# A change to a kernel

A Trainium2 kernel in raw Bass. Each change is traced through the code before it is run; then its result is given, and at the end why.

## The inputs

The reference program's inputs, by name, type and shape:

~~~text
L0_attn_x: float32 [2, 1024, 128]
L0_attn_Wq: float32 [128, 128]
L0_attn_bq: float32 [128]
L0_attn_Wk: float32 [128, 1024]
L0_attn_bk: float32 [1024]
L0_attn_Wv: float32 [128, 1024]
L0_attn_bv: float32 [1024]
L0_attn_Wo: float32 [1024, 128]
L0_attn_bo: float32 [128]
L0_attn_Wc: float32 [8, 64]
L0_ffn_group_centroids: float32 [8, 128]
L0_ffn_expert_centroids: float32 [32, 128]
L0_ffn_bias: float32 [32]
L0_ffn_wg: float32 [32, 128, 256]
L0_ffn_wu: float32 [32, 128, 256]
L0_ffn_wd: float32 [32, 256, 128]
L0_ffn_sg: float32 [128, 256]
L0_ffn_su: float32 [128, 256]
L0_ffn_sd: float32 [256, 128]
~~~

## The kernel

This version passes the check below. Parts that the changes do not touch are left out, as marked.

~~~python
from contextlib import ExitStack
import concourse.bass as bass
from concourse import mybir
F32 = mybir.dt.float32
F32R = mybir.dt.float32r
BF16 = mybir.dt.bfloat16
U32 = mybir.dt.uint32
I32 = mybir.dt.int32
ALU = mybir.AluOpType
ACT = mybir.ActivationFunctionType
AX = mybir.AxisListType
P = 128
B, T, D = 2, 1024, 128
NT = B * T // P
HT = T // P
# ... lines 16 to 18 left out
HID = 256
HC = HID // P
# ... lines 21 to 26 left out
DX = D + 8
X_TOK, X_EXP = D, D + 1
RES = K * B * T
LAYER = 2 * RES
NH, LAT, HD = 16, 64, 8
HG = 4
# ... lines 33 to 39 stand in the diff
LN_PART = {(0, 0): 0, (0, 1): 1, (1, None): 2, (2, 0): 3, (2, 1): 4, (3, None): 5, (4, None): 6, (5, 0): 7, (5, 1): 8}
LN_LAST = ((0, HT - 2), (HT - 2, HT))
C_ID, C_TRI, C_CS, C_ONE, C_I8, C_I32 = 0, 128, 256, 384, 512, 520
C_SQ, C_LQ, C_SK, C_LK, C_S2, C_L2, C_EPS = 552, 553, 554, 555, 556, 557, 558
C_TOK, C_EID, C_K, C_N = 560, 576, 581, 585
ROUTES = [(0, 0, HT // 2), (0, HT // 2, HT), (1, 0, HT), (0, 0, HT), (1, 0, HT - 2), (1, HT - 2, HT)]
# ... lines 46 to 48 left out
TC = 256
NCH = T // TC
VISITS = [(0, g, tuple(range(NCH))) for g in range(NG)] + [(1, g, tuple(range(NCH - 1))) for g in range(NG - 1)] +\
    [(1, NG - 1, tuple(range(NCH)))] + [(1, g, (NCH - 1,)) for g in range(NG - 2, -1, -1)]
STEPS = [(v, c, j, p) for v, (b, g, chunks) in enumerate(VISITS) for c in chunks for j in range(2 * c + 1, -1, -1) for p in range(2)]
UNITS = [(v, c) for v, (b, g, chunks) in enumerate(VISITS) for c in chunks]
FIRST = [min(n for n, s in enumerate(STEPS) if s[0] == v) for v in range(len(VISITS))]
HALF = min(n for n, s in enumerate(STEPS) if VISITS[s[0]][0] == 1)
UNIT_FIRST = [min(n for n, s in enumerate(STEPS) if s[:2] == unit) for unit in UNITS]
UNIT_STEP = [max(n for n, s in enumerate(STEPS) if s[:2] == unit) for unit in UNITS]
UNIT_OF = [UNITS.index(s[:2]) for s in STEPS]
DIAG = [n for n, (v, c, j, p) in enumerate(STEPS) if j >= 2 * c]
U_LAST = len(UNITS) - 1
LOADED = [v for v in range(len(VISITS)) if v < 2 or VISITS[v][:2] != VISITS[v - 2][:2]]
LAG = 3
V_LN1, V_X, V_J, V_ROUTE, V_C = 1, 2, 3, NG, NG + 1
COMB_STEPS = (20, 24, 28, 32)
V_LAST = len(VISITS) - 1
TAIL = len(STEPS) + 1000
# ... lines 68 to 71 left out
SCAT_LAST = list(range(S_COUNT + 3, len(STEPS) + 5))
def steps_of(b):
    return range(HALF) if b == 0 else range(HALF, len(STEPS))
def step_width(n):
    v, c, j, p = STEPS[n]
    return P if j == 2 * c + 1 else TC
def row_items(v):
    items = []
    for U, (vu, c) in enumerate(UNITS):
        if vu == v:
            pieces = [("R", i, k, min(TC, (i + 1) * P - k * TC), hp, (i, k, hp) == (2 * c + 1, c, 1))
# ... lines 83 to 92 left out
    for at, h in ((30, 0), (6, 1)):
        if v == V_X + h:
            items[at:at] = [("J", 1, q, h) for q in range(2)]
# ... lines 96 to 101 left out
N_EARLY = PLAIN.index((0, ("T", 1))) + 1
def row_steps():
    steps, end = [-1] * N_EARLY, 0
    for v, visit in enumerate(VISITS):
        mine = [k for k, (vk, item) in enumerate(PLAIN) if vk == v and k >= N_EARLY]
        last = max(UNIT_FIRST[U] for U, (vu, c) in enumerate(UNITS) if vu == v) - 2
        begin = 0 if v == 0 else max(end, FIRST[v - 1] + 4)
        steps += [begin + i * (last - begin) // len(mine) for i in range(len(mine))]
        end = last
    for U, unit in enumerate(UNITS):
        assert U < 2 or steps[PLAIN.index((unit[0], ("T", U)))] < UNIT_FIRST[U]
    assert steps == sorted(steps)
    return steps
ROWS = sorted([(step, 0, k, *PLAIN[k]) for k, step in enumerate(row_steps())] +
              [(step, 1, k, V_LAST, item) for k, (step, item) in enumerate(EXTRA)])
ROW_STEP = [row[0] for row in ROWS]
ROW_ITEMS = [row[3:] for row in ROWS]
ROW_NUMBER = {item if item[0] != "R" else (v, item): k for k, (v, item) in enumerate(ROW_ITEMS)}
LAST_ROWS = [k for k, step in enumerate(ROW_STEP) if step == TAIL]
def rows_at(step):
    return [k for k, s in enumerate(ROW_STEP) if s == step]
EVAC, RECIP, SCALE_AT, DRAIN = LAG + 1, LAG + 5, LAG + 10, 16
def units_at(step, delay, b):
    return [U for U, s in enumerate(UNIT_STEP) if s + delay == step and VISITS[UNITS[U][0]][0] == b]
LAST = [(0, 1), (1, 3), (3, 6), (6, 8)]
# ... lines 127 to 134 stand in the diff
    xbuf = nc.dram_tensor("xbuf", [SLOTS, DX], F32).ap()
    ybuf = nc.dram_tensor("ybuf", [RES, D], F32).ap()
    qkbuf = nc.dram_tensor("qkbuf", [B, 2, NH, RW, T], F32).ap()
    x_t = x.rearrange("b (n p) d -> p (b n) d", p=P)
    out_t = out.rearrange("b (n p) d -> p (b n) d", p=P)
    with ExitStack() as ctx:
        def sb(name, shape, dt=F32):
            return ctx.enter_context(nc.sbuf_tensor(name, shape, dt))
        def sem(name):
            return ctx.enter_context(nc.semaphore(name))
        PS = ctx.enter_context(nc.psum_tensor("PS", [P, 8, 512], F32))
        def flat(b0, n):
            return PS[:, b0:b0 + n, :].rearrange("p b n -> p (b n)")
        cst = sb("cst", [P, C_N])
        identb = sb("identb", [P, P], BF16)
        trib = sb("trib", [P, P], BF16)
        onesb = sb("onesb", [P, P], BF16)
        causS = sb("causS", [P, P], BF16)
# ... lines 153 to 187 left out
        sdw = sb("sdw", [P, HC, D])
        yg = sb("yg", [P, HT, K, D])
        wv_in = sb("wv_in", [P, NH * LAT])
# ... lines 191 to 195 left out
        Kz = [sb(f"Kz{i}", [P, HG, T], F32R) for i in range(2)]
        mxp = sb("mxp", [P, HT, NCH, HG])
        mxm = sb("mxm", [P, HT, HG])
        M = sb("M", [P, HT, HG, RW])
        pT = sb("pT", [P, 4, 512])
        wq = sb("wq", [P, NH * HD])
        wk = sb("wk", [P, NH * HD])
        qkb = sb("qkb", [P, 2])
        stage = [[sb(f"stage{i}{a}", [P, 512], F32R) for a in range(2)] for i in range(2)]
        den = [sb(f"den{i}", [P, TC]) for i in range(2)]
        rden = [sb(f"rden{i}", [P, 2, TC]) for i in range(2)]
        wcw = pT[:, 0, 0:2 * P - 2 * HD]
        wcT = wcw[:, P - 2 * HD:P].rearrange("p (a d) -> p a d", a=2)
        wq_in = pT[:, 2, 0:P]
        bq2 = pT[0:2, 2, P:2 * P]
# ... lines 211 to 217 stand in the diff
                v = area[:, at:at + shape]
                views.append(v.rearrange(pattern, **sizes) if pattern else v)
                at += shape
# ... lines 221 to 230 stand in the diff
        hp = area_o[:, 2 * HC * 512:2 * HC * 512 + HC * PAIR].rearrange("p (c n) -> p c n", c=HC)
        xeT0, xeT1 = parts(area_o, 4 * HC * 512, *[(PAIR, None, None)] * 2)
        xeT = [xeT0, xeT1]
        rows = (PAIR, "p (t d) -> p t d", dict(d=D))
        xrows = (PT * DX, "p (t d) -> p t d", dict(d=DX))
        yo0, yo1 = parts(area_o, 4 * HC * 512 + 2 * PAIR, rows, rows)
        yo = [yo0, yo1]
        yh, = parts(area_o, 0, (HT * K * D, "p (t k d) -> p t k d", dict(t=HT, k=K)))
        wkT, = parts(area_o, 0, (NH * LAT, None, None))
        wide = (2 * HID, "p (a n) -> p a n", dict(a=2))
        deep = (2 * HC * D, "p (a c n) -> p a c n", dict(a=2, c=HC))
        wgt0, wgt1, wut0, wut1, wdt0, wdt1, xe0, xe1 = parts(
            area_v, 0, wide, wide, wide, wide, deep, deep, xrows, xrows)
# ... lines 244 to 295 left out
        gath = [sem(f"gath{t}") for t in range(HT)]
        gath_h = [sem(f"gath_h{q}") for q in range(len(LAST))]
        term = sem("term")
        total = sem("total")
        last_x = sem("last_x")
# ... lines 301 to 307 stand in the diff
        qk_out = [sem(f"qk_out{j}") for j in range(2)]
        qk_in = [sem(f"qk_in{j}") for j in range(2)]
        qk_const = sem("qk_const")
        qk_half = sem("qk_half")
        m_ready = sem("m_ready")
        st_ready = sem("st_ready")
        exp_done = sem("exp_done")
        pv_done = sem("pv_done")
        den_ready = sem("den_ready")
        y_free = sem("y_free")
# ... lines 318 to 321 left out
        last_norm = sem("last_norm")
# ... lines 323 to 325 left out
        ident = cst[:, C_ID:C_ID + P]
# ... lines 327 to 329 left out
        def _(sp):
# ... lines 331 to 333 left out
            sp.dma_start(cst[:], consts).then_inc(s_const, 16)
# ... lines 335 to 340 left out
            zt = Kz[0][:].rearrange("p h t -> p (h t)").bitcast(F32)
# ... lines 342 to 352 left out
            for a in range(2):
                sp.dma_start(wcT[a * LAT:(a + 1) * LAT, a, :], WcT).then_inc(s_w, 16)
# ... lines 355 to 359 left out
            for k in range(2):
                sp.dma_start(yb_flat[:, k * HG * T:(k + 1) * HG * T], zt).then_inc(s_filly, 16)
            for b in range(B):
                sp.dma_start(qkbuf[b, 0, :, 0:R0, :], Kz[0][:, 1, :].bitcast(F32)).then_inc(qk_const, 16)
                sp.dma_start(qkbuf[b, 1, :, 2:R0, :], Kz[0][0:(R0 - 2) * NH, 1, :].bitcast(F32)).then_inc(qk_const, 16)
                sp.dma_start(qkbuf[b, 1, :, 0:2, :],
                             rden[0][0:4 * NH].rearrange("p a t -> p (a t)")).then_inc(qk_const, 16)
# ... lines 367 to 406 left out
            def projected(k):
                _, b, q, half = ROW_ITEMS[k][1]
                n = 4 * b + 2 * half + q
                cols = slice(512 * half, 512 * half + 512)
                high, low = stage[n % 2]
                sp.wait_ge(row_done, k + 1)
                for r, part in enumerate((high, high, low) if q == 0 else (high, low, high)):
                    sp.dma_start(qkbuf[b, q, :, R0 + HD * r:R0 + HD * r + HD, cols], part[:].bitcast(F32))\
                        .then_inc(qk_out[n % 2], 16)
            def visit_in(v, cols, arrived):
                b, g, chunks = VISITS[v]
                heads = qkbuf[b, :, HG * g:HG * g + HG, :, cols]
                sp.dma_start(Qx[v % 2][:, cols].bitcast(F32), heads[0].rearrange("h r t -> (h r) t")).then_inc(arrived, 16)
                for hh in range(HG):
                    sp.dma_start(Kz[v % 2][RW * hh:RW * hh + RW, hh, cols].bitcast(F32), heads[1, hh]).then_inc(arrived, 16)
            def spread_sums(U):
# ... lines 423 to 425 left out
                for hh in range(HG):
                    for a in range(2):
                        first = LAT * (hh % 2) + RW * a
                        sp.dma_start(rden[U % 2][first:first + RW, hh // 2, :], den[U % 2][RW * hh:RW * hh + RW, :])\
                            .then_inc(rep_done[U % 2], 16)
            for h in range(2):
# ... lines 432 to 440 left out
                visit_in(0, slice(512 * h, 512 * h + 512), (qk_half, qk_in[0])[h])
            visit_in(1, slice(0, T), qk_in[1])
            for step in range(len(STEPS) + DRAIN):
                for b in range(B):
                    for U in units_at(step, RECIP + 2, b):
                        if U < U_LAST:
                            spread_sums(U)
                for k in rows_at(step):
                    if ROW_ITEMS[k][1][0] == "J":
                        projected(k)
                if step in FIRST[1:-1] and FIRST.index(step) + 1 in LOADED:
                    v = FIRST.index(step) + 1
                    if v == NG:
                        for j in range(2):
                            sp.wait_ge(qk_out[j], 16 * 6 * 2)
                    sp.wait_ge(st_ready, step)
                    visit_in(v, slice(0, T), qk_in[v % 2])
            sp.wait_ge(pv_done, len(STEPS))
            expert_pairs(1)
            for q, (t0, t1) in enumerate(LAST):
# ... lines 461 to 472 left out
        def _(pool):
            def zero_k(k, done):
                nc.gpsimd.memset(Kz[k][:].rearrange("p h t -> p (h t)").bitcast(F32), 0.0).then_inc(done, 1)
# ... lines 476 to 481 left out
            def scatter_one(L, H, t, k):
                for f, route in enumerate(ROUTES):
# ... lines 484 to 488 left out
            def heads(b):
                for N in steps_of(b):
                    for U in units_at(N, SCALE_AT, b):
                        if U < U_LAST:
                            scale(U)
                    scatter_some(N)
                for step in range(steps_of(b)[-1] + 1, steps_of(b)[-1] + 1 + DRAIN):
                    for U in units_at(step, SCALE_AT, b):
                        if U < U_LAST:
                            scale(U)
                    scatter_some(step)
            def scatter_some(step):
                for H, steps in enumerate((SCAT_STEPS, SCAT_LAST)):
                    if step in steps:
                        tk = steps.index(step)
# ... lines 504 to 510 stand in the diff
            def results(L):
                pool.wait_ge(s_filly, 32)
                if L:
                    pool.wait_ge(comb, NT)
                with pool.Fori(0, NPAIR // 2) as it:
                    for j in range(2):
                        for a, tiles in enumerate(((0, 1), (2, 3, 4))):
                            pool.wait_ge(y_sb, it * 4 + (2 * NPAIR * L + 2 * j + a + 3))
                            pool.sem_inc(y_begun, 1)
                            for t in tiles:
                                pool.indirect_dma_start(
                                    ybuf[:, :], bass.IndirectOffsetOnAxis(ap=yidx[:, j, t:t + 1], axis=0),
                                    yo[j][:, t, :], None, bounds_check=RES - 1, oob_is_err=False).then_inc(y_out[j], 16)
            scatter(0, 0, 0, HT)
# ... lines 525 to 531 stand in the diff
                scatter_one(1, 1, tk // K, tk % K)
            results(1)
        @block.scalar
        def _(act):
            act.wait_ge(s_const, 16)
            n_tables = [0]
            def load_table(function):
                nc.scalar.activation(table[:, n_tables[0]:n_tables[0] + 1], cst[0:1, C_ONE:C_ONE + 1], function)
                n_tables[0] += 1
            def ln_std_dev(r, part=None):
                a, b = LN_FIRST[part] if r in (0, 2) else LN_LAST[part] if r == 5 else (0, HT)
                if not part or r == 5:
                    load_table(ACT.Sqrt)
                act.wait_ge(ln_stat, LN_PART[r, part] + 1)
                nc.scalar.activation(std[:, a:b], mv[:, a:b, 1], ACT.Sqrt, bias=cst[:, C_EPS:C_EPS + 1])
# ... lines 547 to 550 left out
            def ln_scaled(r, H, halves=(0, 1)):
                for q in halves:
                    act.wait_ge(xnT_ps, 2 * LN_TURN[r] + q + 1)
                    nc.scalar.activation(xnT[:, H * T + 512 * q:H * T + 512 * q + 512], PS[:, q, :], ACT.Copy)\
                        .then_inc(xnT_ready, 1)
            def gates(f):
                H, a, b = ROUTES[f]
                load_table(ACT.Exp)
                act.wait_ge(gd_ready, f + 1)
                nc.scalar.activation(ge[:, H, a:b], gd[:, H, a:b], ACT.Exp).then_inc(ge_ready, 1)
# ... lines 561 to 564 left out
            def silu_rows(L, q):
                for c in range(HC):
# ... lines 567 to 586 left out
            def turned(L, it, j):
                act.wait_ge(xeT_ps, it * 2 + (NPAIR * L + j + 1))
                nc.scalar.activation(xeT[j][:], flat(0, 2)[:, 0:PAIR], ACT.Copy).then_inc(xeT_sb, 1)
            def pair(L, it, j):
                for a in range(2):
                    for c in range(HC):
# ... lines 593 to 596 left out
                    turned(L, it + j, 1 - j)
            def high_part(k):
                _, b, q, half = ROW_ITEMS[k][1]
                n = 4 * b + 2 * half + q
                act.wait_ge(row_ps, k + 1)
# ... lines 602 to 629 stand in the diff
                for j in tiles:
                    if b and j == 2:
                        ln_std_dev(4)
# ... lines 633 to 641 stand in the diff
                        ln_std_dev(3)
                    for k in rows_at(N):
                        if ROW_ITEMS[k][1][0] == "J":
                            high_part(k)
                    if N == FIRST[V_ROUTE] + 1:
                        gates(L1)
                    if N == S_ROWS:
                        ln_std_dev(5, 0)
                    if N == S_GATE:
                        gates(4)
# ... lines 652 to 659 stand in the diff
            for H in range(2):
                if H:
                    ln_std_dev(1)
                else:
                    ln_std_dev(0, 0)
# ... lines 665 to 678 left out
            load_table(ACT.Exp)
# ... lines 680 to 685 left out
            for t in range(LAST_PE + 1):
                if t < LAST_PE:
                    if t in dict(LAST):
                        act.wait_ge(gath_h[[t0 for t0, t1 in LAST].index(t)], 16)
                    for k in range(K):
                        ins = nc.scalar.activation(yh[:, t, k, :], yh[:, t, k, :], ACT.Copy,
                                                   scale=gate[:, 1, t * K + k:t * K + k + 1])
                    ins.then_inc(term, 1)
                if t:
                    act.wait_ge(total, t)
                    nc.scalar.activation(xs[:, HT + t - 1, :], PS[:, (t - 1) % 4, 0:D], ACT.Copy).then_inc(last_x, 1)
        @block.vector
        def _(dve):
# ... lines 699 to 703 left out
            tt, ts, stt = nc.vector.tensor_tensor, nc.vector.tensor_scalar, nc.vector.scalar_tensor_tensor
# ... lines 705 to 714 left out
            nc.vector.memset(den[0][:], 0.0).then_inc(y_ps, 2)
            nc.vector.memset(gsum[:], 0.0)
            link(nc.vector.memset(mxm[:], 0.0))
            def halves():
                dve.wait_ge(s_const, 16)
                nc.vector.tensor_copy(identb[:], ident)
                nc.vector.tensor_copy(trib[:], cst[:, C_TRI:C_TRI + P])
                nc.vector.tensor_copy(onesb[:], cst[:, C_ONE:C_ONE + P])
                link(nc.vector.tensor_copy(causS[:], cst[:, C_CS:C_CS + P]))
                nc.vector.memset(gsum[:], 0.0).then_inc(s_cst, 1)
            def centroid_squares():
                dve.wait_ge(s_cen, 48)
                link(tt(cenn[:], cen[:], cen[:], ALU.mult))
                nc.vector.tensor_reduce(csq[:, 0:1], cenn[:], AX.X, ALU.add).then_inc(s_csq, 1)
            def centroids():
# ... lines 730 to 732 left out
                ts(cenn[:], cen[:], csq[:, 3:4], None, ALU.mult).then_inc(s_cnn, 1)
            def fold():
                dve.wait_ge(s_w, N_W)
                dve.wait_ge(s_wk, 1)
                ts(wq[:], wq_in, SCALE, None, ALU.mult)
                nc.vector.tensor_copy(wk[:], PS[:, 6, 0:P])
                ts(qkb[:, 0:1], PS[:, 7, 2 * P:2 * P + 1], SCALE, None, ALU.mult)
# ... lines 740 to 754 left out
            def ln_spread(r, part, a, b):
# ... lines 756 to 758 left out
            def ln_rows(r, H, part, a, b):
                dve.wait_ge(ln_std, LN_PART[r, part] + 1)
                link(nc.vector.reciprocal(rstd[:, a:b], std[:, a:b]))
                link(tt(rn[:, a:b], dev[:, a:b], rstd[:, a:b], ALU.mult))
# ... lines 763 to 766 left out
                for t in range(a, b):
                    ts(xn[:, H * HT + t, 0:D], xs[:, H * HT + t, :], mv[:, t, 0:1], rstd[:, t:t + 1], ALU.subtract, ALU.mult)\
# ... lines 769 to 783 left out
            def route_scores(f):
# ... lines 785 to 793 left out
                link(tt(gs[:, a:b], sc[:, :, 0:G], rn[:, a:b].unsqueeze(2).broadcast_to([P, n, G]), ALU.mult))
                tt(es[:, a:b], sc[:, :, G:G + E], rn[:, a:b].unsqueeze(2).broadcast_to([P, n, E]), ALU.mult)\
                    .then_inc(sc_read if f <= L1 else row_done, 1)
            def route_groups(f):
# ... lines 798 to 803 left out
                link(tt(es[:, a:b], es[:, a:b], ebb[:].unsqueeze(1).broadcast_to([P, n, E]), ALU.add))
# ... lines 805 to 811 left out
                link(tt(geq[:, a * KG:b * KG], cst[:, C_I8:C_I8 + G].unsqueeze(1).broadcast_to([P, n * KG, G]),
                        idf[:, a:b].rearrange("p t k -> p (t k)").unsqueeze(2).broadcast_to([P, n * KG, G]), ALU.is_equal))
                link(nc.vector.tensor_reduce(gm[:, a:b], geq[:, a * KG:b * KG].rearrange("p (t k) g -> p t g k", k=KG), AX.X, ALU.add))
                ts(pen[:, a:b], gm[:, a:b], 1.0e9, -1.0e9, ALU.mult, ALU.add)
                gmf = gm[:, a:b].rearrange("p t g -> p (t g)").unsqueeze(2).broadcast_to([P, n * G, EG])
                pnf = pen[:, a:b].rearrange("p t g -> p (t g)").unsqueeze(2).broadcast_to([P, n * G, EG])
                mkf = mk[:, a:b].rearrange("p t (g e) -> p (t g) e", e=EG)
                link(tt(mkf, es[:, a:b].rearrange("p t (g e) -> p (t g) e", e=EG), gmf, ALU.mult))
                link(tt(mkf, mkf, pnf, ALU.add))
            def route_experts(f):
# ... lines 822 to 826 left out
                tt(gd[:, H, a:b], v8[:, a:b, 0:K], v8[:, a:b, 0:1].broadcast_to([P, n, K]), ALU.subtract).then_inc(gd_ready, 1)
# ... lines 828 to 831 left out
            def route_hot(f):
                H, a, b = ROUTES[f]
                n = b - a
                link(tt(oh[:, a * K:b * K], cst[:, C_I32:C_I32 + E].unsqueeze(1).broadcast_to([P, n * K, E]),
                        eif[:, a:b].rearrange("p t k -> p (t k)").unsqueeze(2).broadcast_to([P, n * K, E]), ALU.is_equal))
# ... lines 837 to 839 left out
            def route_slots(f, counts=None):
# ... lines 841 to 845 left out
                tt(ge[:, H, a:b], ge[:, H, a:b], gsum[:, a:b].unsqueeze(2).broadcast_to([P, n, K]), ALU.mult)
# ... lines 847 to 850 left out
                link(tt(pc[:, a * K:b * K].rearrange("p (t k) e -> p t k e", k=K), oh[:, a * K:b * K].rearrange("p (t k) e -> p t k e", k=K),
                        cnt.unsqueeze(2).broadcast_to([P, n, K, E]), ALU.mult))
                link(nc.vector.tensor_reduce(pos[:, a * K:b * K], pc[:, a * K:b * K], AX.X, ALU.add))
                ts(over[:, a * K:b * K], pos[:, a * K:b * K], float(CAP), float(SKIP), ALU.is_gt, ALU.mult)
                ts(keep[:, a * K:b * K], pos[:, a * K:b * K], float(CAP), 0.5, ALU.is_le, ALU.mult)
                link(stt(slf[:, a * K:b * K], eif[:, a:b].rearrange("p t k -> p (t k)"), float(CAP), pos[:, a * K:b * K], ALU.mult, ALU.add))
                nc.vector.tensor_copy(xn[:, H * HT + a:H * HT + b, X_EXP:X_EXP + K], eif[:, a:b])
                ts(xn[:, H * HT + a:H * HT + b, X_TOK], cst[:, C_TOK + H * HT + a:C_TOK + H * HT + b],
                   float(LAYER if f >= L1 else 0), None, ALU.add)
                link(tt(gate[:, H, a * K:b * K], ge[:, H, a:b].rearrange("p t k -> p (t k)"), keep[:, a * K:b * K], ALU.mult))
# ... lines 861 to 867 left out
            def hidden_rows(L, q):
                for c in range(HC):
# ... lines 870 to 873 left out
                    tt(hb[q % 2][:, c, :], sil[q % 2][:, c, :], PS[:, 4 + c, :], ALU.mult).then_inc(sh_h, 1)
            def shared_x(L, q):
                dve.wait_ge(sh_y, 4 * L + q + 1)
                xq = xs[:, 4 * q:4 * q + 4, :].rearrange("p t d -> p (t d)")
                stt(xq, PS[:, 6 + q % 2, :], 0.5, xq, ALU.mult, ALU.add).then_inc(sh_x, 1)
            def result_rows(L, it, j):
# ... lines 880 to 882 left out
                tt(hit[:], xe[j][:, :, X_EXP:X_EXP + K], eid[:].unsqueeze(2).broadcast_to([P, PT, K]), ALU.is_equal)\
# ... lines 884 to 886 left out
                tt(hit[:], hit[:], cst[:, C_K:C_K + K].unsqueeze(1).broadcast_to([P, PT, K]), ALU.mult).then_inc(idx_step, 1)
# ... lines 888 to 895 left out
            def experts(L):
                link(nc.vector.tensor_copy(eid[:], cst[:, C_EID:C_EID + PT]))
# ... lines 898 to 900 left out
            def two_pairs(L, it):
                for j in range(2):
                    result_rows(L, it, j)
                    for a in range(2):
                        for c in range(HC):
# ... lines 906 to 908 left out
                            tt(hp[:, c, a * CAP:(a + 1) * CAP], sil[a][:, c, 0:CAP], PS[:, 4 + c, 0:CAP], ALU.mult)\
# ... lines 910 to 925 left out
            def combine_tiles(H, y, tiles, wait_results):
                n, first = len(tiles), n_dve[0] + 1
                for k in range(K):
                    for i, t in enumerate(tiles):
# ... lines 930 to 934 left out
                        ins = stt(xt, y[:, t, k, :], gate[:, H, t * K + k:t * K + k + 1], xt, ALU.mult, ALU.add)
# ... lines 936 to 954 left out
            def max_parts(c):
                two = slice(2 * c, 2 * c + 2)
                link(nc.vector.tensor_reduce(mxm[:, two], mxp[:, two].rearrange("p i c h -> p i h c"), AX.X, ALU.max))
                link(ts(M[:, two, :, 0].bitcast(F32R), mxm[:, two], -1.0, None, ALU.mult))
                stt(M[:, two, :, 1].bitcast(F32R), mxm[:, two], -1.0, M[:, two, :, 0], ALU.mult, ALU.subtract)\
                    .then_inc(m_ready, 1)
            def q_with_max(k):
                v, c = UNITS[ROW_ITEMS[k][1][1]]
                dve.wait_ge(row_ps, k + 1)
                q = Qx[v % 2][:, c * TC:(c + 1) * TC]
                tt(q, PS[:, k % 2, 0:TC], q.bitcast(F32), ALU.add).then_inc(row_done, 1)
# ... lines 966 to 969 left out
            def row_item(k):
                Gi, item = ROW_ITEMS[k]
                if item[0] == "J":
                    low_part(k)
                elif item[0] == "R":
                    row_max(Gi, k)
                elif item[0] == "T":
                    q_with_max(k)
                elif item[0] == "X":
                    ln1_half(k)
                elif item[0] == "O":
                    dve.wait_ge(row_ps, k + 1)
                    xt = xs[:, HT + item[1], :]
                    tt(xt, PS[:, k % 2, 0:D], xt, ALU.add).then_inc(row_done, 1)
                elif item[0] == "Y":
                    dve.wait_ge(row_ps, k + 1)
                    dve.wait_ge(v_ps, 2 * HT)
                    nc.vector.tensor_copy(xnT[:, T + item[1] * P:T + item[2] * P], PS[:, k % 2, 0:(item[2] - item[1]) * P]).then_inc(row_done, 1)
                elif item[0] == "S":
                    route_scores(item[1])
                else:
                    f = item[1]
                    H, a, b = ROUTES[f]
                    dve.wait_ge(row_ps, k + 1)
# ... lines 994 to 1000 stand in the diff
                    ins.then_inc(rec_ready, 1)
            def inverses(step, b):
                for half in range(2):
                    for U in units_at(step, RECIP + half, b):
                        invert(U, half)
            def heads(b):
                for N in steps_of(b):
# ... lines 1008 to 1010 left out
                    for k in rows_at(N):
                        row_item(k)
# ... lines 1013 to 1017 left out
                    for at, step in ((S_GROUP, route_groups), (S_EXP, route_experts), (S_HOT, route_hot)):
                        if N == at:
# ... lines 1020 to 1022 left out
                for step in range(steps_of(b)[-1] + 1, steps_of(b)[-1] + 1 + DRAIN):
                    inverses(step, b)
            def last_stats(part):
                dve.wait_ge(row_done, ROW_NUMBER["O", LN_LAST[part][1] - 1] + 1)
                ln_stats(1, *LN_LAST[part])
                ln_spread(5, part, *LN_LAST[part])
# ... lines 1029 to 1037 stand in the diff
                for k in LAST_ROWS[0:2]:
                    row_item(k)
                last_stats(1)
                ln_rows(5, 1, 1, *LN_LAST[1])
                for k in LAST_ROWS[2:4]:
                    row_item(k)
# ... lines 1044 to 1046 left out
                row_item(LAST_ROWS[4])
# ... lines 1048 to 1057 left out
            def add_x(b, i):
                dve.wait_ge(wo_ps, HT * b + i + 1)
                xt = xs[:, HT * b + i, :]
                tt(xt, PS[:, 2 + i % 2, 0:D], xt, ALU.add).then_inc(wo_x, 1)
# ... lines 1062 to 1079 left out
            for k in range(2):
                row_item(k)
            dve.wait_ge(comb, HT)
            ln_half(1)
            for k in range(2, N_EARLY):
                row_item(k)
# ... lines 1086 to 1096 left out
        def _(pe):
            mm = nc.tensor.matmul
# ... lines 1099 to 1107 left out
            def scores(f, r):
                H, a, b = ROUTES[f]
                pe.wait_ge(xnT_ready, 2 * LN_TURN[r] + (1 if b < HT else 2))
                for t in range(a, b):
                    c0 = (H * HT + t) * P
                    ins = mm(PS[:, score_bank(f), t * (G + E):(t + 1) * (G + E)], xnT[:, c0:c0 + P], cenT[:], start=True, stop=True)
                ins.then_inc(sc_ready, 1)
            def counts(f, bank=None):
# ... lines 1116 to 1119 left out
                for j in range(t1 - 1):
# ... lines 1121 to 1123 left out
                    mm(cols(a, t1).rearrange("p (t e) -> p t e", e=E), onesb[:],
                       sel[:, j:j + 1, :].broadcast_to([P, t1 - a, E]), start=(j == 0), stop=False, skip_group_check=True)
                mm(cols(t0, t1), trib[:], sel[:, t0:t1, :].rearrange("p t e -> p (t e)"), start=False, stop=True,
                   skip_group_check=True).then_inc(cum_ready if bank is None else row_ps, 1)
# ... lines 1128 to 1133 left out
            def down_rows(L, q):
# ... lines 1135 to 1137 left out
                for c in range(HC):
                    for t in range(4):
                        ins = mm(PS[:, 6 + q % 2, t * D:(t + 1) * D], hb[q % 2][:, c, t * P:(t + 1) * P], sdw[:, c, :],
                                 start=(c == 0 and t == 0), stop=(c == HC - 1), skip_group_check=True)
                ins.then_inc(sh_y, 1)
            def gate_up_rows(L, q):
                for c in range(HC):
                    n = 8 * L + 2 * q + c
                    if q:
                        pe.wait_ge(sh_h, n - 1)
                    rhs = xnT[:, 512 * q:512 * q + 512]
                    mm(PS[:, 2 + c, :], sgw[:, c * P:(c + 1) * P], rhs, start=True, stop=True)
                    mm(PS[:, 4 + c, :], suw[:, c * P:(c + 1) * P], rhs, start=True, stop=True).then_inc(sh_gu, 1)
# ... lines 1151 to 1157 stand in the diff
                out_early(two[0])
                replicate()
                pe.wait_ge(row_done, two[1] - 1)
                out_early(two[1])
                pe.wait_ge(last_norm, 1)
                for k in two:
                    out_late(k)
                gate_up_rows(1, 1)
                for k in LAST_ROWS[2:4]:
                    row_item(k)
                down_rows(1, 0)
                row_item(LAST_ROWS[4])
                gate_up_rows(1, 2)
                down_rows(1, 1)
                gate_up_rows(1, 3)
                down_rows(1, 2)
# ... lines 1174 to 1184 stand in the diff
            def experts(L):
                pe.wait_ge(sh_x, 4 * L + 4)
                turn(L, 0, 0)
                with pe.Fori(0, NPAIR // 2 - 1) as it:
                    for j in range(2):
# ... lines 1190 to 1192 left out
            def turn(L, it, j):
                pe.wait_ge(x_in[j], it * 16 + (16 * NPAIR // 2 * L + 16))
                for t in range(PT):
                    ins = nc.tensor.transpose(flat(0, 2)[:, t * P:(t + 1) * P], xe[j][:, t, 0:D], ident)
# ... lines 1197 to 1213 left out
            def gate_up(L, it, j, a):
                rhs = xeT[j][:, a * CAP:(a + 1) * CAP]
                for c in range(HC):
                    pe.wait_ge(h_ready, it * 8 + (4 * NPAIR * L + 4 * j + 2 * a + c + 1))
                    mm(PS[:, 2 + c, 0:CAP], wgt[j][:, a, c * P:(c + 1) * P], rhs, start=True, stop=True)
                    mm(PS[:, 4 + c, 0:CAP], wut[j][:, a, c * P:(c + 1) * P], rhs, start=True, stop=True)\
                        .then_inc(gu_ready, 1)
            def down(L, it, j, a, t):
                first = t == 2 * a
                bank, slot = 6 + a, t - 2 * a
                for c in range(HC):
# ... lines 1225 to 1228 left out
                    ins = mm(PS[:, bank, slot * D:(slot + 1) * D], hp[:, c, t * P:(t + 1) * P], wdt[j][:, a, c, :],
                             start=(first and c == 0), stop=(c == HC - 1), skip_group_check=True)
                return ins
            def value_half(b, j, c):
                if j >= 2 and c == 0:
                    pe.wait_ge(v_a, HT * b + j - 1)
                ins = mm(PS[:, 4 + 2 * (j % 2) + c, :], xnT[:, (HT * b + j) * P:(HT * b + j + 1) * P],
# ... lines 1236 to 1241 left out
            def row_item(k):
                Gi, item = ROW_ITEMS[k]
                if k >= 2:
                    pe.wait_ge(row_done, k - 1)
                if item[0] == "J":
                    project(k, *item[1:])
                elif item[0] == "R":
                    row_scores(k, Gi, *item[1:])
                elif item[0] == "T":
                    max_rows(k, item[1])
                elif item[0] == "X":
                    for t in range(4):
                        tile = 4 * item[1] + t
                        pe.wait_ge(xn_ready, HT * 3 + tile + 1)
                        ins = nc.tensor.transpose(PS[:, k % 2, t * P:(t + 1) * P], xn[:, HT + tile, 0:D], ident)
                    ins.then_inc(row_ps, 1)
                elif item[0] == "O":
                    out_row(PS[:, k % 2, 0:D], 1, item[1]).then_inc(row_ps, 1)
                elif item[0] == "Y":
                    for t in range(item[1], item[2]):
                        pe.wait_ge(xn_ready, HT * 5 + t + 1)
                        ins = nc.tensor.transpose(PS[:, k % 2, (t - item[1]) * P:(t - item[1] + 1) * P], xn[:, HT + t, 0:D], ident)
                    ins.then_inc(row_ps, 1)
                elif item[0] == "S":
                    H, a, b = ROUTES[item[1]]
                    pe.wait_ge(row_done, max(n for it, n in ROW_NUMBER.items() if it[0] == "Y" and it[2] <= b) + 1)
                    for t in range(a, b):
                        c0 = (H * HT + t) * P
                        ins = mm(PS[:, k % 2, t * (G + E):(t + 1) * (G + E)], xnT[:, c0:c0 + P], cenT[:], start=True, stop=True)
                    ins.then_inc(row_ps, 1)
                else:
                    counts(item[1], k % 2)
            def project(k, b, q, half):
                if b:
                    pe.wait_ge(row_done, ROW_NUMBER[("X", 1)] + 1)
                mm(PS[:, k % 2, :], (wq, wk)[q][:], xnT[:, b * T + 512 * half:b * T + 512 * half + 512],
                   start=True, stop=True).then_inc(row_ps, 1)
            def row_scores(k, v, i, c, w, hp, last):
                if v == 0 and i < HT // 2:
                    pe.wait_ge(qk_half, 16 * (HG + 1))
                else:
                    pe.wait_ge(qk_in[v % 2], 16 * (HG + 1) * loads(v))
                diag = c == i // 2
                for hh in range(2):
                    ins = mm(PS[:, k % 2, hh * w:(hh + 1) * w], Qx[v % 2][:, i * P:(i + 1) * P],
                             Kz[v % 2][:, 2 * hp + hh, TC * c:TC * c + w], start=(hh == 0), stop=not diag, skip_group_check=True)
                if diag:
                    ins = mm(PS[:, k % 2, 0:2 * w].rearrange("p (h w) -> p h w", h=2)[:, :, w - P:w], identb[:],
                             causS[:].unsqueeze(1).broadcast_to([P, 2, P]), start=False, stop=True, skip_group_check=True)
# ... lines 1291 to 1295 left out
                    ins = nc.tensor.transpose(PS[:, k % 2, a * P:(a + 1) * P], M[:, 2 * c + a].rearrange("p h r -> p (h r)"), ident)
                ins.then_inc(row_ps, 1)
            def s_cols(N):
                v, c, j, p = STEPS[N]
                w = step_width(N)
# ... lines 1301 to 1337 stand in the diff
                    out_proj(b, i)
                pe.wait_ge(wo_x, HT * (b + 1))
            def out_proj(b, i):
                n = HT * b + i
                if i >= 2:
                    pe.wait_ge(wo_x, n - 1)
                out_row(PS[:, 2 + i % 2, 0:D], b, i).then_inc(wo_ps, 1)
            def out_early(k):
                _, i = ROW_ITEMS[k][1]
                o = PS[:, k % 2, 0:D]
                mm(o, cst[0:1, C_ONE:C_ONE + P], brow[:], start=True, stop=False)
                for c in range(2, 8):
                    mm(o, yT[:, c, i * P:(i + 1) * P], wo_in[:, c, :], start=False, stop=False)
            def out_late(k):
                _, i = ROW_ITEMS[k][1]
                for c in range(2):
                    ins = mm(PS[:, k % 2, 0:D], yT[:, c, i * P:(i + 1) * P], wo_in[:, c, :], start=False, stop=(c == 1))
                ins.then_inc(row_ps, 1)
            def out_row(o, b, i):
                pe.wait_ge(norm_done, max(U for U, (v, c) in enumerate(UNITS) if VISITS[v][0] == b and c == i // 2) + 1)
                mm(o, cst[0:1, C_ONE:C_ONE + P], brow[:], start=True, stop=False)
                for c in range(8):
                    ins = mm(o, yT[:, c, i * P:(i + 1) * P], wo_in[:, c, :], start=False, stop=(c == 7))
# ... lines 1361 to 1381 left out
            for c in range(8):
                mm(PS[:, 6, c * 2 * HD:(c + 1) * 2 * HD], wkT[:, c * P:(c + 1) * P], wc2, start=True, stop=True)
            mm(PS[:, 7, 2 * P:2 * P + 1], bq2[0:1, :], cst[0:1, C_ONE:C_ONE + 1], start=True, stop=True)
            for c in range(8):
                mm(PS[:, 7, 2 * P + 1:2 * P + 2], wcw[:, P - 2 * HD - 2 * HD * c:2 * P - 2 * HD - 2 * HD * c], bk2[:, c, 0:1],
                   start=(c == 0), stop=(c == 7))
            mm(PS[0:1, 7, P:2 * P], cst[0:1, C_ONE:C_ONE + 1], bor, start=True, stop=False)
            for c in range(8):
                ins = mm(PS[0:1, 7, P:2 * P], bvc[:, c:c + 1], wo_in[:, c, :], start=False, stop=(c == 7))
# ... lines 1391 to 1394 left out
            for h in range(2):
                ln_half(2, 0, h)
                pe.wait_ge(xnT_ready, 5 + h)
                for k in range(2 * h, 2 * h + 2):
                    row_item(k)
                if h == 0:
                    for j in range(HT // 2):
                        value_tile(0, j)
            for i, k in enumerate(range(4, N_EARLY)):
                row_item(k)
# ... lines 1405 to 1414 stand in the diff
                    ln(4, 0)
                if j == 6:
                    scores(L1, 4)
                value_tile(1, j)
            pe.wait_ge(v_a, 2 * HT)
# ... lines 1420 to 1423 left out
            for t in range(LAST_PE):
# ... lines 1425 to 1427 left out
                mm(o, ident, xs[:, HT + t, :], start=True, stop=False)
                pe.wait_ge(term, t + 1)
                for k in range(K):
                    ins = mm(o, ident, yh[:, t, k, :], start=False, stop=(k == K - 1))
# ... lines 1432 to 1435 left out
def shape_constants():
# ... lines 1437 to 1444 left out
    r = np.arange(P) % RW
# ... lines 1446 to 1455 left out
    c[:, C_ONE:C_ONE + P] = 1.0
    return c
def layouts(inputs):
    import numpy as np
    a = {n: np.asarray(inputs[n]) for n in _INS[1:10]}
    pairs = NH * LAT // P
# ... lines 1462 to 1486 left out
~~~

## The check

Each version is built for the chip and then run in the instruction-level simulator with its race detector on. The run must end, and the outputs must be finite and agree with the reference within bounds. A version can fail by a data race, a semaphore race, a deadlock, NaN or inf, wrong values, a read of memory that it has not written, or a refusal by the build. The simulator fills memory that was never written with NaN and refuses most reads of bytes that still belong to an earlier tile. The race detector takes semaphore waits and drains, with what follows from them, as order. Queue order serves between TensorE's matmuls and transposes, except in the row-tile case below; on another engine it does not order a compute instruction's write after an earlier compute instruction's read, whatever the distance. It also counts as data races, when nothing orders them, two engines on one PSUM bank and 32-partition quadrant, reads included; two matmuls from different row tiles of one tiling mode into one bank and quadrant; and two Pool instructions in which different Q7 cores both read or both write the same 16 partitions, the cores being counted from each operand's start partition. A wait on an engine's compute instruction covers its earlier compute instructions. Most reads of SBUF or PSUM bytes last written under another tensor's name are refused, padding included.

## Change 1, to the kernel above

~~~diff
--- before.py
+++ after.py
@@ -33,7 +33,7 @@
 NG = NH // HG
 RW = 32
 R0 = RW - 3 * HD
-VP = 3 * LAT
+B_DEN = 6
 SCALE = 1.0 / 8.0
 NEG = -1.0e30
 LN_FIRST = ((0, HT // 2), (HT // 2, HT))
@@ -127,8 +127,10 @@
 LAST_PE = 6
 def loads(v):
     return sum(u <= v and u % 2 == v % 2 for u in LOADED)
-def pv_bank(U, a):
-    return 4 + 2 * (U % 2) + a
+def pv_bank(U):
+    return 5 + 2 * (U % 2)
+def s_bank(N):
+    return 2 + N % 3
 def score_bank(f):
     return {1: 4, 3: 2, 5: 4}.get(f, 6)
 def program(nc, x, Wq, bq, WkT, bk, Wv, bv, Wo, bo, WcT, gcen, ecen, ebias, wg, wu, wd, sg, su, sd, consts, out):
@@ -211,7 +213,7 @@
         bor = pT[0:1, 2, 2 * P:3 * P]
         cen, cenn = [pT[0:G + E, 3, k * P:(k + 1) * P] for k in range(2)]
         area_o = sb("area_o", [P, HT * NH * LAT])
-        area_v = sb("area_v", [P, HT * NH // 2 * VP])
+        area_v = sb("area_v", [P, 12 * HC * 512])
         def parts(area, first, *shapes):
             views, at = [], first
             for shape, pattern, sizes in shapes:
@@ -221,10 +223,7 @@
             assert at <= area.shape[1]
             return views
         yT = area_o[:].rearrange("p (c t) -> p c t", c=NH // 2)
-        vs = area_v[:].rearrange("p (j c k l) -> p j c k l", j=HT, c=NH // 2, k=3)
-        def value_and_ones(j, h):
-            at = (j * NH // 2 + h // 2) * VP + h % 2 * LAT
-            return area_v[:, at:at + P]
+        vs = area_v[:, 0:HT * NH * LAT].rearrange("p (j n) -> p j n", j=HT)
         half = ("p (c n) -> p c n", dict(c=HC))
         sil0, sil1, hb0, hb1 = parts(area_v, 8 * HC * 512, *[(HC * 512, *half)] * 4)
         sil, hb = [sil0, sil1], [hb0, hb1]
@@ -301,7 +300,6 @@
         comb = sem("comb")
         v_ps = sem("v_ps")
         v_a = sem("v_a")
-        v_ones = sem("v_ones")
         row_ps = sem("row_ps")
         row_done = sem("row_done")
         high_ready = sem("high_ready")
@@ -504,7 +502,7 @@
                         scatter_one(1, H, tk // K, tk % K)
             def scale(U):
                 g, c = VISITS[UNITS[U][0]][1], UNITS[U][1]
-                pool.wait_ge(y_free, 2 * (U + 1))
+                pool.wait_ge(y_free, U + 1)
                 pool.wait_ge(rep_done[U % 2], 16 * 2 * HG * (U // 2 + 1))
                 y = yT[:, 2 * g:2 * g + 2, c * TC:(c + 1) * TC]
                 nc.gpsimd.tensor_tensor(y, y, rden[U % 2][:], ALU.mult).then_inc(norm_done, 1)
@@ -525,7 +523,6 @@
             scatter(0, 1, 0, HT)
             zero_k(1, s_zero1)
             results(0)
-            nc.gpsimd.memset(vs[:, :, :, 1, :], 1.0).then_inc(v_ones, 1)
             for b in range(B):
                 heads(b)
             for tk in range(len(SCAT_LAST), K * HT):
@@ -602,28 +599,20 @@
                 if n >= 2:
                     act.wait_ge(qk_out[n % 2], 16 * 3 * (n // 2))
                 nc.scalar.activation(stage[n % 2][0][:], PS[:, k % 2, :], ACT.Identity, bias=qkb[:, q:q + 1]).then_inc(high_ready, 1)
-            def sums(U, p):
+            def sums_out(U):
                 act.wait_ge(pv_done, UNIT_STEP[U] + 1)
                 if U >= 2:
                     act.wait_ge(rep_done[U % 2], 16 * 2 * HG * (U // 2))
-                for a in range(2):
-                    hh = 2 * p + a
-                    ins = nc.scalar.activation(den[U % 2][RW * hh:RW * hh + RW, :],
-                                               PS[LAT * (1 - a):LAT * (1 - a) + RW, pv_bank(U, a), TC * p:TC * p + TC], ACT.Copy)
-                ins.then_inc(den_ready, 1)
-            def latents(U, a):
+                nc.scalar.activation(den[U % 2][:], PS[:, B_DEN, TC * (U % 2):TC * (U % 2) + TC], ACT.Copy).then_inc(den_ready, 1)
+            def latents(U):
                 g, c = VISITS[UNITS[U][0]][1], UNITS[U][1]
                 act.wait_ge(pv_done, UNIT_STEP[U] + 1)
-                lanes = slice(LAT * a, LAT * a + LAT)
-                nc.scalar.activation(yT[lanes, 2 * g:2 * g + 2, c * TC:(c + 1) * TC],
-                                     PS[lanes, pv_bank(U, a), :].rearrange("p (c t) -> p c t", c=2), ACT.Copy).then_inc(y_free, 1)
+                nc.scalar.activation(yT[:, 2 * g:2 * g + 2, c * TC:(c + 1) * TC],
+                                     PS[:, pv_bank(U), :].rearrange("p (c t) -> p c t", c=2), ACT.Copy).then_inc(y_free, 1)
             def unit_out(step, b):
-                for part in range(4):
+                for part, evacuate in enumerate((sums_out, latents)):
                     for U in units_at(step, EVAC + part, b):
-                        if part < 2:
-                            sums(U, part)
-                        else:
-                            latents(U, part - 2)
+                        evacuate(U)
             def values(b, tiles):
                 if b:
                     act.wait_ge(wo_ps, HT)
@@ -633,9 +622,7 @@
                     if b and j == 4:
                         ln_scaled(4, 0)
                     act.wait_ge(v_ps, HT * b + j + 1)
-                    nc.scalar.activation(vs[:, j, :, 0:3:2, :],
-                                         flat(4 + 2 * (j % 2), 2).rearrange("p (c k l) -> p c k l", k=2, l=LAT),
-                                         ACT.Copy).then_inc(v_a, 1)
+                    nc.scalar.activation(vs[:, j, :], flat(4 + 2 * (j % 2), 2), ACT.Copy).then_inc(v_a, 1)
             def heads(b):
                 for N in steps_of(b):
                     if N == FIRST[V_LN1]:
@@ -652,8 +639,8 @@
                     w = 2 * step_width(N)
                     act.wait_ge(st_ready, N + 1)
                     if N >= 4:
-                        act.wait_ge(pv_done, N - 3)
-                    nc.scalar.activation(pT[:, N % 4, 0:w], PS[:, 2 + N % 2, 0:w], ACT.Exp).then_inc(exp_done, 1)
+                        act.wait_ge(pv_done, N // 2 * 2 - 2)
+                    nc.scalar.activation(pT[:, N % 4, 0:w], PS[:, s_bank(N), 0:w], ACT.Exp).then_inc(exp_done, 1)
                     unit_out(N, b)
                 for step in range(steps_of(b)[-1] + 1, steps_of(b)[-1] + 1 + DRAIN):
                     unit_out(step, b)
@@ -994,7 +981,7 @@
                     route_slots(f, PS[:, k % 2, (H * HT + a) * E:(H * HT + b) * E])
                     nc.vector.memset(gsum[:, a:b], 0.0).then_inc(row_done, 1)
             def invert(U, half):
-                dve.wait_ge(den_ready, 2 * U + 2)
+                dve.wait_ge(den_ready, U + 1)
                 part = den[U % 2][:, P * half:P * half + P]
                 ins = nc.vector.reciprocal(part, part)
                 if half:
@@ -1029,9 +1016,9 @@
             def last_norms():
                 g, c = VISITS[UNITS[U_LAST][0]][1], UNITS[U_LAST][1]
                 dve.wait_ge(rep_ps, 1)
-                dve.wait_ge(y_free, 2 * (U_LAST + 1))
+                dve.wait_ge(y_free, U_LAST + 1)
                 y = yT[:, 2 * g:2 * g + 2, c * TC:(c + 1) * TC]
-                tt(y, y, PS[:, pv_bank(U_LAST, 0), :].rearrange("p (c t) -> p c t", c=2), ALU.mult).then_inc(last_norm, 1)
+                tt(y, y, PS[:, pv_bank(U_LAST), :].rearrange("p (c t) -> p c t", c=2), ALU.mult).then_inc(last_norm, 1)
             def last_part():
                 last_norms()
                 hidden_rows(1, 0)
@@ -1151,7 +1138,7 @@
             def last_part():
                 two = LAST_ROWS[0:2]
                 pe.wait_ge(exp_done, len(STEPS))
-                pe.wait_ge(y_free, 2 * U_LAST)
+                pe.wait_ge(y_free, U_LAST)
                 gate_up_rows(1, 0)
                 pe.wait_ge(row_done, two[0] - 1)
                 pe.wait_ge(norm_done, U_LAST)
@@ -1174,11 +1161,11 @@
                 down_rows(1, 3)
             def replicate():
                 pe.wait_ge(rec_ready, U_LAST + 1)
-                pe.wait_ge(y_free, 2 * (U_LAST + 1))
+                pe.wait_ge(y_free, U_LAST + 1)
                 for p in range(2):
                     for a in range(2):
                         row = RW * (2 * p + a)
-                        ins = mm(PS[LAT * a:LAT * a + LAT, pv_bank(U_LAST, 0), TC * p:TC * p + TC],
+                        ins = mm(PS[LAT * a:LAT * a + LAT, pv_bank(U_LAST), TC * p:TC * p + TC],
                                  ident[:, row:row + 1].broadcast_to([P, LAT]), den[U_LAST % 2][:],
                                  start=(p == 0), stop=True, skip_group_check=True)
                 ins.then_inc(rep_ps, 1)
@@ -1301,37 +1288,56 @@
                 t1 = (c + 1) * TC
                 if N in UNIT_FIRST:
                     pe.wait_ge(row_done, ROW_NUMBER[("T", UNIT_OF[N])] + 1)
-                if N >= 2:
-                    pe.wait_ge(exp_done, N - 1)
+                if N >= 3:
+                    pe.wait_ge(exp_done, N - 2)
                 for a in range(2):
-                    ins = mm(PS[:, 2 + N % 2, a * w:(a + 1) * w], Kz[v % 2][:, 2 * p + a, j * P:(j + 1) * P],
+                    ins = mm(PS[:, s_bank(N), a * w:(a + 1) * w], Kz[v % 2][:, 2 * p + a, j * P:(j + 1) * P],
                              Qx[v % 2][:, t1 - w:t1], start=(a == 0), stop=N not in DIAG, skip_group_check=True)
-                if N in DIAG:
-                    ins = mm(PS[:, 2 + N % 2, 0:2 * w].rearrange("p (h w) -> p h w", h=2)[:, :, 0:P], causS[:],
-                             identb[:].unsqueeze(1).broadcast_to([P, 2, P]), start=False, stop=True, skip_group_check=True)
-                ins.then_inc(st_ready, 1)
+                if N not in DIAG:
+                    ins.then_inc(st_ready, 1)
+            def s_mask(N):
+                w = step_width(N)
+                mm(PS[:, s_bank(N), 0:2 * w].rearrange("p (h w) -> p h w", h=2)[:, :, 0:P], causS[:],
+                   identb[:].unsqueeze(1).broadcast_to([P, 2, P]), start=False, stop=True, skip_group_check=True).then_inc(st_ready, 1)
             def pv(N):
                 v, c, j, p = STEPS[N]
                 w = step_width(N)
                 U = UNIT_OF[N]
                 if N in UNIT_FIRST and U >= 2:
-                    pe.wait_ge(y_free, 2 * (U - 1))
+                    pe.wait_ge(y_free, U - 1)
                 pe.wait_ge(exp_done, N + 1)
                 for a in range(2):
                     h = VISITS[v][1] * HG + 2 * p + a
-                    ins = mm(PS[:, pv_bank(U, a), (p + 1) * TC - w:(p + 1) * TC], value_and_ones(j, h), pT[:, N % 4, a * w:(a + 1) * w],
-                             start=(N in UNIT_FIRST), stop=(j == 0), skip_group_check=True)
-                ins.then_inc(pv_done, 1)
+                    mm(PS[LAT * a:LAT * a + LAT, pv_bank(U), (p + 1) * TC - w:(p + 1) * TC], vs[:, j, h * LAT:(h + 1) * LAT],
+                       pT[:, N % 4, a * w:(a + 1) * w], start=(N in UNIT_FIRST), stop=(j == 0), skip_group_check=True)
+            def p_sums(N):
+                v, c, j, p = STEPS[N]
+                w = step_width(N)
+                end = TC * (UNIT_OF[N] % 2) + TC
+                for hh in range(HG):
+                    ins = mm(PS[RW * hh:RW * hh + RW, B_DEN, end - w:end], cst[:, C_ONE:C_ONE + RW],
+                             pT[:, (N - 1 + hh // 2) % 4, hh % 2 * w:(hh % 2 + 1) * w],
+                             start=(N - 1 in UNIT_FIRST), stop=(j == 0), skip_group_check=True)
+                ins.then_inc(pv_done, 2)
             def heads(b):
                 steps = steps_of(b)
-                for N in steps:
-                    s_cols(N)
-                    if N - LAG in steps:
-                        pv(N - LAG)
-                    for k in rows_at(N):
-                        row_item(k)
-                for N in steps[-LAG:]:
-                    pv(N)
+                for N in steps[::2]:
+                    two = (N, N + 1)
+                    for n in two:
+                        s_cols(n)
+                    if N in DIAG:
+                        for n in two:
+                            s_mask(n)
+                    for n in two:
+                        for k in rows_at(n):
+                            row_item(k)
+                    if N > steps[0]:
+                        two_pv(N - 2)
+                two_pv(steps[-2])
+            def two_pv(N):
+                pv(N)
+                pv(N + 1)
+                p_sums(N + 1)
             def out_rows(b):
                 pe.wait_ge(exp_done, steps_of(b)[-1] + 1)
                 for i in range(HT):
@@ -1405,10 +1411,9 @@
                 if i < HT:
                     value_half(0, HT // 2 + i // 2, i % 2)
             pe.wait_ge(v_a, HT)
-            pe.wait_ge(v_ones, 1)
             heads(0)
             out_rows(0)
-            pe.wait_ge(y_free, 2 * NCH * NG)
+            pe.wait_ge(y_free, NCH * NG)
             pe.wait_ge(row_done, sum(s < HALF for s in ROW_STEP))
             for j in range(HT):
                 if j == 4:
~~~

### Trace

1. Hunks in order.
- Constants: `VP` goes, `B_DEN = 6` arrives.
- `pv_bank(U)` gives 5 or 7; `s_bank(N)` gives 2, 3, 4.
- `area_v` becomes `[P, 12 * HC * 512]`.
- `vs` becomes `[P, HT, NH*LAT]`; `value_and_ones` goes.
- Semaphore `v_ones` goes.
- Pool: `scale` waits `y_free` at `U + 1`; the ones memset goes.
- ACT: `sums_out` is one read of bank 6, `latents` one read of bank 5 or 7; `values` writes `vs[:, j, :]`; exp uses `s_bank` and `pv_done` at `N // 2 * 2 - 2`.
- DVE: `invert` and `last_norms` get new counts and a new bank.
- PE: `last_part`, `replicate`, `s_cols`, `s_mask`, `pv`, `p_sums`, `heads`, `two_pv`; the `v_ones` wait goes and the batch wait becomes `NCH * NG`.

2. Size of `area_v`. Before: 8 * 8 * 192 = 12288 floats. Now: 12 * 2 * 512 = 12288. `sil`/`hb` start at 8192 and take 4 * 1024, ending at 12288. `vs` takes 8 * 1024 = 8192 and fits. Nothing reads ones from `vs` any more; the ones now come from `cst[:, C_ONE:C_ONE + RW]`, 32 of 128 columns set to 1.0 by the host constants. The removed memset and both ends of `v_ones` leave together. Closed.

3. Score banks. `s_cols(N)` reuses the bank of N-3 and waits `exp_done >= N - 2`, which is exp(N-3) finished. Bank 4 is first used at N = 2, after `pe.wait_ge(v_a, HT)`, so the value evacuations of banks 4..7 are over. For `DIAG` steps `st_ready` comes from `s_mask`, otherwise from `s_cols`. Both steps of a pair share j, so both are diagonal or neither is. Each step increments once, in step order. Closed.

4. `pT` reuse and liveness. exp(4) and exp(5) wait `pv_done >= 2`, which `p_sums(1)` gives with `then_inc(pv_done, 2)`. That is PE's trip N = 2: `s_cols(2)`, `s_cols(3)` (needs `exp_done >= 1`), then `two_pv(0)` (needs `exp_done >= 2`). In trip N = 4, `s_cols(4)` and `s_cols(5)` need `exp_done` 2 and 3, given by exps 1 and 2, which have no `pv_done` wait. No cycle. `p_sums(1)` reads slots (0 + hh // 2) % 4, that is 0, 0, 1, 1, the right heads. Closed.

5. Accumulation in bank 5 or 7. `start` is true only at the unit's first step (p = 0), for partitions 0-63 and 64-127 separately. Each clears the bits of its own two quadrants over the whole bank. The p = 1 columns then find clear bits and overwrite; at j = 2c+1 only the upper 128 columns are touched and j = 2c overwrites the others. Values are right.

6. Accumulation in bank 6. Head hh writes partitions 32hh..32hh+31, one quadrant each, columns `end - w:end`. Unit U+1's start clears unit U's bits, not its data, and U's sums are complete by then. Numerically right. All M = 32 outputs start at 0/32/64/96 and K = 128, so the column tiles are legal and no row tiles differ.

7. Who guards banks 5 and 7? `latents(U)` reads `pv_bank(U)`. The next writer of that bank is unit U+2, whose first `pv` waits `y_free >= U + 1`, counting latents 0..U. Closed.

8. Who guards bank 6? Every unit writes it, at columns `TC * (U % 2)`, so units alternate columns but not banks. Reader: `nc.scalar.activation(den[U % 2][:], PS[:, B_DEN, ...])`, all 128 partitions. The Trainium skill's PSUM page says any two different engines on the same bank × quadrant collide, even at disjoint columns; the guard must be by bank and quadrant. Does a wait keep unit U+1's `p_sums` off `sums_out(U)`?

9. Real numbers: unit 0 (c = 0) is steps 0..3, unit 1 (c = 1) steps 4..11. `EVAC` = LAG + 1 = 4, so ACT issues `sums_out(0)` at N = 7, after exp(7) and before exp(8). Its wait is `pv_done >= 4`. exp(7) waits `st_ready >= 8` and `pv_done >= 7 // 2 * 2 - 2 = 4`.
PE trip N = 6: `s_cols(6)`, `s_cols(7)`, masks (`st_ready` reaches 8), row items, then `two_pv(4)`, with `p_sums(5)` writing bank 6 in all four quadrants. Its waits are `exp_done` 5 and 6. ACT may therefore reach `sums_out(0)` without `p_sums(5)` being done, for 4 is all it asks of `pv_done`.
PE trip N = 8: `s_cols(8)` and `s_cols(9)` wait `exp_done` 6 and 7; `two_pv(6)` waits 7 and 8. `exp_done = 8` is exp(7), which precedes `sums_out(0)` on ACT. `p_sums(7)` thus becomes free just as ACT starts reading bank 6.

10. Could another wait of PE cover it? `y_free` at unit 1's first `pv` is not tested (`U >= 2`). For unit U+1 generally it asks `y_free >= U`, covering latents only to U-1. `den_ready` is waited on only by DVE in `invert`, placed at `RECIP` = 8 steps after the unit's end, so step 11 for unit 0, behind the row items of steps 6 to 8 in DVE order. PE's `row_done` waits at those trips ask only for `k - 1`, hence earlier rows. `rep_done` and `norm_done` come later still. Only `exp_done >= 9` or more, set by exp(8) after the read, orders PE; that reaches `two_pv(8)`, too late for `p_sums(5)` and `p_sums(7)`. The suspicion stands: ACT reads columns 0-255 of bank 6 while PE writes columns 384-511 (`p_sums(5)`, w = 128) or 256-511 (`p_sums(7)`) of it, unordered.

11. A middle unit ending at e: `sums_out(U)` sits after exp(e+4); `p_sums(e+2)` and `p_sums(e+4)` wait at most `exp_done` e+3 and e+5. Same gap at each following unit of the batch.

12. Remaining places. `den[U % 2]` is held by the `rep_done` wait. At the batch boundary `y_free >= 16` covers `sums_out` too, since it precedes `latents` on ACT. U_LAST = 31 uses bank 7; `gate_up_rows(1, 0)` takes banks 2..5 after `exp_done` for all steps and `y_free >= 31`, which covers bank 5's latents(30). `replicate` waits `y_free >= 32`, so bank 7 is read first. Counts of one per unit agree in `scale`, `invert` and `last_norms`. These close.

13. Weighing: sizes, counts, sums and liveness hold. The one fault is bank 6, shared by both unit parities with no wait from the sums' reader back to PE, first met at steps 5 to 7. It needs no special schedule for the detector, as nothing orders the pair. The forecast is a PSUM bank data race between TensorE's `p_sums` and ScalarE's `sums_out`.

Verdict before the run: it fails with a data race (chance of passing: 4 in 100).

### Result

The version failed with a data race.

~~~text
PsumBankConflict: PSUM bank conflict (core 0): Activation READ(PS) and the earlier PE WRITE(PS) both use PSUM bank 6, partitions 0-31, and nothing orders them: the earlier instruction is PE instruction #669 and engine Activation is only synchronized with PE instructions through #659.
Prior Instruction I-5864 :  PE Matmult out=[dt.float32@PS_set+3456:[[4096, 32], [1, 128]]] in=[dt.float32@pT_set:[[2048, 128], [1, 128]], dt.float32@cst_set+384:[[585, 128], [1, 32]]] start_tensor_calc=True stop_tensor_calc=False tile_size=(128, 32) tile_position=(0, 0) 
Current Instruction I-1563 : ACT Activation wait:S[pv_done]>=4 out=[dt.float32@den0_set:[[256, 128], [1, 256]]] in=[dt.float32@PS_set+3072:[[4096, 128], [1, 256]], 0, 1, 0] func=ActivationFunctionType.Copy  update:S[den_ready]++1
~~~

## Trying a fix

Step 10 found this fault. The Matmult at PS+3456 (bank 6, column 384, 32 partitions, start True) is `p_sums(5)` with hh = 0. The Activation at PS+3072, waiting `pv_done` >= 4, is `sums_out(0)`. PE needs a `den_ready` wait before each later unit's first sums.

~~~diff
--- before.py
+++ after.py
@@ -1315,4 +1315,6 @@
                 w = step_width(N)
                 end = TC * (UNIT_OF[N] % 2) + TC
+                if N - 1 in UNIT_FIRST and UNIT_OF[N]:
+                    pe.wait_ge(den_ready, UNIT_OF[N])
                 for hh in range(HG):
                     ins = mm(PS[RW * hh:RW * hh + RW, B_DEN, end - w:end], cst[:, C_ONE:C_ONE + RW],
~~~

`den_ready` rises once per `sums_out`, so the count U covers units 0 to U-1 before unit U writes bank 6. The new risk is deadlock. For a unit ending at e, the wait comes in trip e+3, after `s_cols(e+4)`, masks and rows; exp(e+4) and `sums_out` need only `pv_done` e+1, already given. Left-out waits of ScalarE on VectorE, or a second hidden fault, remain a moderate risk. Chance of passing: 85 in 100.

The patched version passed the check.

The pass confirms that the `den_ready` wait closes the race and that the patched version builds and runs without deadlock; it was not run on a chip. It is a cure that keeps the change, giving up the overlap of a unit's first sums with the previous `sums_out`. The same wait could stand before `pv(N)` in `two_pv`. The forecast's "need only `pv_done` e+1" is false: exp also waits `st_ready`, and `sums_out` waits `rep_done` for `U >= 2`.

## Why change 1 failed

The deciding rule is in the check and the Trainium skill's PSUM page: two engines on one bank × quadrant conflict, even at disjoint columns, so alternating columns by unit parity keeps one unit's sums from overwriting the other's but does not remove the conflict. Before the change `pv_bank` alternated banks by parity, and the next writer of a bank waited for its reader through `y_free`. On a chip an overlap raises `PSUM_COLLISION` and can return wrong data, by the same page.

The trace in hindsight. The forecast was right. Steps 8, 9 and 10 decided it, and they hold: both unit parities share bank 6, ACT's waits leave `p_sums(5)` open, and no PE wait covers the reader in time.

The patched version's pass supports steps 2 to 5, 7 and 12, whose lines it keeps, though no run tested any of those hunks alone. The race between `sums_out(0)` and `p_sums(7)` is not named by the message, which reports one pair; the wait before unit 1's first sums orders that pair too.

To carry over. When per-unit PSUM results that alternated banks are packed into one bank at alternating columns, check that the next unit's first write in a quadrant is ordered, directly or through other waits, after the previous unit's reader of that quadrant, because PSUM needs ordering by bank and quadrant, not by column.
